# A change to a kernel

A Trainium2 kernel in Tile. Each change is traced through the code before it is run; then its result is given, and at the end why.

## The inputs

The reference program's inputs, by name, type and shape:

~~~text
L0_attn_x: float32 [16, 256, 128]
L0_attn_ln_g: float32 [128]
L0_attn_ln_b: float32 [128]
L0_attn_w_qkv: float32 [1024, 128]
L0_attn_w_out: float32 [128, 512]
L0_ffn_router_w: float32 [128, 8]
L0_ffn_router_b: float32 [8]
L0_ffn_sw1: float32 [128, 256]
L0_ffn_sb1: float32 [256]
L0_ffn_sw2: float32 [256, 128]
L0_ffn_sb2: float32 [128]
L0_ffn_rw1: float32 [8, 128, 256]
L0_ffn_rb1: float32 [8, 256]
L0_ffn_rw2: float32 [8, 256, 128]
L0_ffn_rb2: float32 [8, 128]
L1_attn_ln_w: float32 [128]
L1_attn_ln_b: float32 [128]
L1_attn_uv_w: float32 [640, 128]
L1_attn_uv_b: float32 [640]
L1_attn_gamma: float32 [2, 128]
L1_attn_beta: float32 [2, 128]
L1_attn_w: float32 [127]
L1_attn_o_w: float32 [128, 256]
L1_attn_o_b: float32 [128]
L1_ffn_gate_w: float32 [32, 128]
L1_ffn_gate_bias: float32 [32]
L1_ffn_expert_gate: float32 [32, 64, 128]
L1_ffn_expert_up: float32 [32, 64, 128]
L1_ffn_expert_down: float32 [32, 128, 64]
L1_ffn_shared_gate: float32 [128, 128]
L1_ffn_shared_up: float32 [128, 128]
L1_ffn_shared_down: float32 [128, 128]
~~~

## The kernel

This version passes the check below.

~~~python
import math
from contextlib import ExitStack
import numpy as np
import concourse.bass as bass
import concourse.tile as tile
from concourse import mybir
from concourse.masks import make_identity
from concourse._compat import with_exitstack
F32 = mybir.dt.float32
I32 = mybir.dt.int32
U32 = mybir.dt.uint32
AF = mybir.ActivationFunctionType
ALU = mybir.AluOpType
AX = mybir.AxisListType
PSUM = bass.MemoryType.PSUM
P = 128
B, N, D = 16, 256, 128
T = B * N
G = 512
NG = T // G
NC = G // P
HEADS, DH = 8, 64
E0, H0 = 8, 256
E1, I1 = 32, 64
NGRP = 4
GE = E1 // NGRP
RT = 256
NT0 = 2 * T // RT + E0 - 1
W0 = 2 * H0 + 2
EPS = 1e-5
NEG = -3.4028234663852886e38
TAKEN = -(2.0 ** 127)
ROUTED = 2.5
VEC = {}
for _n, _k in (("ln_g", 1), ("ln_b", 1), ("sb1", 2), ("sb2", 1), ("ln_w1", 1), ("ln_b1", 1),
               ("ub", 2), ("bb", 1), ("bsb", 1), ("g", 2), ("gs", 2), ("be", 2), ("bes", 2), ("ob", 1)):
    VEC[_n] = (sum(k for _, k in VEC.values()), _k)
NVEC = sum(k for _, k in VEC.values())
@with_exitstack
def two_layers(ctx: ExitStack, tc: tile.TileContext, a: dict, out: bass.AP):
    nc = tc.nc
    x_d = a["x"]
    const = ctx.enter_context(tc.tile_pool(name="const", bufs=1))
    keep = ctx.enter_context(tc.tile_pool(name="keep", bufs=NG))
    small = ctx.enter_context(tc.tile_pool(name="small", bufs=4))
    ps = ctx.enter_context(tc.tile_pool(name="ps", bufs=1, space=PSUM))
    rows = ctx.enter_context(tc.tile_pool(name="rows", bufs=2, space=bass.MemoryType.DRAM))
    banks = {"s": 2, "t": 2, "o": 1, "mm": 3}
    turn = [["mm"], 0]
    def bank(tag, name):
        return ps.tile([P, G], F32, tag=tag, name=name, bufs=banks[tag])
    def mm_tile(name):
        tags, n = turn
        turn[1] += 1
        return bank(tags[n % len(tags)], name)
    def acc_tile(name):
        return bank("t", name)
    def load(name, shape, src=None, eng=None, pool=const):
        t = pool.tile(shape, F32, tag=name, name=name)
        (eng or nc.scalar).dma_start(out=t, in_=a[name] if src is None else src)
        return t
    xs = []
    for g in range(NG):
        xg = const.tile([P, NC, D], F32, tag=f"x{g}", name=f"x{g}")
        xs.append(xg)
    x_r = x_d.rearrange("(g c p) d -> g p c d", p=P, c=NC)
    nc.sync.dma_start(out=xs[0], in_=x_r[0])
    vec = load("vec", [P, NVEC])
    first = ExitStack()
    w_a = first.enter_context(tc.tile_pool(name="w_a", bufs=1))
    wv = load("wv", [P, 512], pool=w_a)
    wqk = load("wqk", [P, 512], pool=w_a)
    wqks = load("wqks", [P, 512], pool=w_a)
    cosq = load("cosq", [P, N], pool=w_a, eng=nc.sync)
    sinq = load("sinq", [P, N], pool=w_a, eng=nc.sync)
    cosk = load("cosk", [P, N], pool=w_a, eng=nc.sync)
    sink = load("sink", [P, N], pool=w_a, eng=nc.sync)
    mask = load("mask", [P, 2, N], pool=w_a, eng=nc.sync)
    wo = load("wo", [P, 4, D], pool=w_a)
    rtw = load("rtw", [P, E0])
    rtb = load("rtb", [P, NC, E0], src=a["rtb"].partition_broadcast(P))
    tie0 = load("tie0", [P, E0 * E0], src=a["tie0"].partition_broadcast(P))
    for g in range(1, NG):
        nc.sync.dma_start(out=xs[g], in_=x_r[g])
    upper = load("upper", [P, P])
    steps = load("steps", [P, T // RT], src=a["steps"].partition_broadcast(P))
    tiles = load("tiles", [P, NT0], src=a["tiles"].partition_broadcast(P))
    sw1 = load("sw1", [P, H0])
    sw2 = load("sw2", [P, 2, D])
    rb2 = load("rb2", [E0, D])
    gtw = load("gtw", [P, E1])
    gtb = load("gtb", [P, NC, E1], src=a["gtb"].partition_broadcast(P))
    tieg = load("tieg", [P, NGRP * NGRP], src=a["tieg"].partition_broadcast(P))
    def col(name, i=0):
        at = VEC[name][0] + i
        return vec[:, at : at + 1]
    ident = const.tile([P, P], F32, tag="ident", name="ident")
    make_identity(nc, ident)
    mhalf = const.tile([P, NC], F32, tag="mhalf", name="mhalf")
    nc.gpsimd.memset(mhalf, -0.5)
    ones = const.tile([P, P], F32, tag="ones", name="ones")
    nc.gpsimd.memset(ones, 1.0)
    xn_all = w_a.tile([P, NG * NC, D], F32, tag="xn_all", name="xn_all")
    r2_all = const.tile([P, NG, NC], F32, tag="r2_all", name="r2_all")
    rk_all = const.tile([P, NG * NC, E0], F32, tag="rk_all", name="rk_all")
    pr_all = const.tile([P, NG * NC, E0], F32, tag="pr_all", name="pr_all")
    w0_all = const.tile([P, NG * NC, E0], F32, tag="w0_all", name="w0_all")
    slot_w = const.tile([P, 2, NG * NC], F32, tag="slot_w", name="slot_w")
    slot_at = const.tile([P, 2, NG * NC], U32, tag="slot_at", name="slot_at")
    tile_off = const.tile([P, NT0], I32, tag="tile_off", name="tile_off")
    x_rows = rows.tile([NT0 * RT, D], F32, tag="x_rows", name="x_rows", bufs=1)
    y_rows = rows.tile([NT0 * RT, D], F32, tag="y_rows", name="y_rows", bufs=1)
    def normalise(dst, src, name):
        st = small.tile([P, NC, 6], F32, tag="bst", name=f"bst_{name}")
        mv = small.tile([P, NC, 2], F32, tag="bmv", name=f"bmv_{name}")
        for c in range(NC):
            nc.vector.bn_stats(out=st[:, c, :], in_=src[:, c, :])
        for c in range(NC):
            nc.vector.bn_aggr(out=mv[:, c, :], in_=st[:, c, :])
        ve = small.tile([P, NC], F32, tag="bve", name=f"bve_{name}")
        nc.vector.tensor_scalar(ve, mv[:, :, 1], EPS, None, ALU.add)
        rs = small.tile([P, NC], F32, tag="brs", name=f"brs_{name}")
        nc.gpsimd.tensor_tensor(rs, ve, mhalf, ALU.pow)
        for c in range(NC):
            nc.vector.tensor_scalar(
                dst[:, c, :], src[:, c, :], mv[:, c, 0:1], rs[:, c : c + 1], ALU.subtract, ALU.mult
            )
        return mv[:, :, 1], rs
    def again(r2, var, rs, name):
        ve = small.tile([P, NC], F32, tag="bve2", name=f"bve2_{name}")
        nc.vector.tensor_tensor(ve, rs, rs, ALU.mult)
        nc.vector.tensor_tensor(ve, ve, var, ALU.mult)
        nc.vector.tensor_scalar(ve, ve, EPS, None, ALU.add)
        nc.gpsimd.tensor_tensor(r2, ve, mhalf, ALU.pow)
    def scaled(dst, src, r2):
        for c in range(NC):
            nc.vector.tensor_scalar(dst[:, c, :], src[:, c, :], r2[:, c : c + 1], None, ALU.mult)
    def transposed(src, name):
        t = mm_tile(name)
        for c in range(NC):
            nc.tensor.transpose(t[:, c * P : (c + 1) * P], src[:, c, :], ident)
        return t
    def weights_transposed(w, n, pool, name):
        t = mm_tile(f"{name}_ps")
        for c in range(NC):
            nc.tensor.transpose(t[:n, c * P : (c + 1) * P], w[:, c, :], ident)
        s = pool.tile([n, G], F32, tag=name, name=name)
        nc.vector.tensor_copy(s, t[:n, :])
        return s
    def stored(wT, n, name):
        d = rows.tile([n, G], F32, tag=f"rows{n}", name=f"rows_{name}")
        nc.sync.dma_start(out=d, in_=wT)
        return d
    def before(rank, v, tie, n, name):
        v_o = v.unsqueeze(2).to_broadcast([P, NC, n, n])
        v_i = v.unsqueeze(3).to_broadcast([P, NC, n, n])
        gt = small.tile([P, NC, n, n], F32, tag=f"gt{n}", name=f"gt_{name}", bufs=2)
        eq = small.tile([P, NC, n, n], F32, tag=f"eq{n}", name=f"eq_{name}", bufs=2)
        nc.vector.tensor_tensor(gt, v_o, v_i, ALU.is_gt)
        nc.vector.tensor_tensor(eq, v_o, v_i, ALU.is_equal)
        nc.vector.tensor_tensor(
            eq.rearrange("p c i j -> p c (i j)"),
            eq.rearrange("p c i j -> p c (i j)"),
            tie.unsqueeze(1).to_broadcast([P, NC, n * n]),
            ALU.mult,
        )
        nc.vector.tensor_tensor(gt, gt, eq, ALU.add)
        nc.vector.tensor_reduce(rank, gt, AX.X, ALU.add)
    def route0(g, xnT):
        ps_r = mm_tile(f"rt_{g}")
        ps_r = ps_r[:, : NC * E0].rearrange("p (c e) -> p c e", e=E0)
        for c in range(NC):
            nc.tensor.matmul(ps_r[:, c, :], xnT[:, c * P : (c + 1) * P], rtw, start=True, stop=True)
        yield
        lg = small.tile([P, NC, E0], F32, tag="lg", name=f"lg_{g}")
        nc.vector.tensor_tensor(lg, ps_r, rtb, ALU.add)
        mx = small.tile([P, NC], F32, tag="rmx", name=f"rmx_{g}")
        nc.vector.tensor_reduce(mx, lg, AX.X, ALU.max)
        nc.vector.tensor_tensor(lg, lg, mx.unsqueeze(2).to_broadcast([P, NC, E0]), ALU.subtract)
        pr = pr_all[:, g * NC : (g + 1) * NC, :]
        nc.scalar.activation(pr, lg, AF.Exp)
        yield
        sm = small.tile([P, NC], F32, tag="rsm", name=f"rsm_{g}")
        nc.vector.tensor_reduce(sm, pr, AX.X, ALU.add)
        nc.vector.reciprocal(sm, sm)
        nc.vector.tensor_tensor(pr, pr, sm.unsqueeze(2).to_broadcast([P, NC, E0]), ALU.mult)
        before(rk_all[:, g * NC : (g + 1) * NC, :], pr, tie0, E0, f"r0_{g}")
        yield
    scattered = []
    def places0(wk):
        nch = NG * NC
        fl = lambda t: t.rearrange("p n e -> p (n e)")
        top, sel = (wk.tile([P, nch, E0], F32, tag=f"m{i}", name=f"m{i}", bufs=1) for i in range(2))
        nc.vector.tensor_scalar(fl(sel), fl(rk_all), 2.0, None, ALU.is_lt)
        nc.vector.tensor_scalar(fl(top), fl(rk_all), 0.0, None, ALU.is_equal)
        nc.vector.tensor_tensor(fl(w0_all), fl(sel), fl(pr_all), ALU.mult)
        acc = sel
        for i in range(5):
            k = 1 << i
            nxt = wk.tile([P, nch, E0], F32, tag=f"cum{i % 2}", name=f"cum{i}", bufs=1)
            nc.vector.tensor_copy(nxt[:, :k, :], acc[:, :k, :])
            nc.vector.tensor_tensor(nxt[:, k:, :], acc[:, k:, :], acc[:, : nch - k, :], ALU.add)
            acc = nxt
        ex = wk.tile([P, nch, E0], F32, tag="ex", name="ex", bufs=1)
        nc.vector.tensor_tensor(ex, acc, sel, ALU.subtract)
        pos_ps = mm_tile("pos_ps")[:, : nch * E0]
        nc.tensor.matmul(pos_ps, upper, fl(sel), start=True, stop=False)
        nc.tensor.matmul(pos_ps, ones, fl(ex), start=False, stop=True)
        cnt = mm_tile("cnt_ps")[:, :E0]
        nc.tensor.matmul(cnt, ones, acc[:, nch - 1, :], start=True, stop=True)
        ns = T // RT
        full = wk.tile([P, E0, ns], F32, tag="full", name="full", bufs=1)
        nc.vector.tensor_tensor(
            full, cnt.unsqueeze(2).to_broadcast([P, E0, ns]), steps.unsqueeze(1).to_broadcast([P, E0, ns]), ALU.is_gt
        )
        used = wk.tile([P, E0], F32, tag="used", name="used", bufs=1)
        nc.vector.tensor_reduce(used, full, AX.X, ALU.add)
        low = wk.tile([P, E0, E0], F32, tag="low", name="low", bufs=1)
        nc.vector.tensor_tensor(
            low, used.unsqueeze(1).to_broadcast([P, E0, E0]), tie0.rearrange("p (i j) -> p i j", j=E0), ALU.mult
        )
        begin = wk.tile([P, E0], F32, tag="begin", name="begin", bufs=1)
        nc.vector.tensor_reduce(begin, low, AX.X, ALU.add)
        row0 = wk.tile([P, E0], F32, tag="row0", name="row0", bufs=1)
        nc.vector.tensor_scalar(row0, begin, float(RT), None, ALU.mult)
        pos = wk.tile([P, nch, E0], F32, tag="pos", name="pos", bufs=1)
        nc.vector.tensor_tensor(
            pos, pos_ps.rearrange("p (n e) -> p n e", e=E0), row0.unsqueeze(1).to_broadcast([P, nch, E0]), ALU.add
        )
        nc.vector.tensor_tensor(fl(sel), fl(sel), fl(top), ALU.subtract)
        for s, m in enumerate((top, sel)):
            at = wk.tile([P, nch, E0], F32, tag="at", name=f"at{s}", bufs=1)
            nc.vector.tensor_tensor(at, m, pos, ALU.mult)
            atr = wk.tile([P, nch], F32, tag="atr", name=f"atr{s}", bufs=1)
            nc.vector.tensor_reduce(atr, at, AX.X, ALU.add)
            nc.vector.tensor_copy(slot_at[:, s, :], atr)
        for s, m in enumerate((top, sel)):
            nc.vector.tensor_tensor(m, m, pr_all, ALU.mult)
            nc.vector.tensor_reduce(slot_w[:, s, :], m, AX.X, ALU.add)
        le = wk.tile([P, NT0, E0], F32, tag="le", name="le", bufs=1)
        nc.vector.tensor_tensor(
            le, begin.unsqueeze(1).to_broadcast([P, NT0, E0]), tiles.unsqueeze(2).to_broadcast([P, NT0, E0]), ALU.is_le
        )
        ex_t = wk.tile([P, NT0], F32, tag="ex_t", name="ex_t", bufs=1)
        nc.vector.tensor_reduce(ex_t, le, AX.X, ALU.add)
        nc.vector.tensor_scalar(ex_t, ex_t, -1.0, None, ALU.add)
        off = wk.tile([P, NT0], F32, tag="off", name="off", bufs=1)
        nc.vector.tensor_scalar(off, ex_t, float(P), None, ALU.mult)
        nc.vector.tensor_copy(tile_off, off)
    def scatter0(n):
        for s in range(2):
            ins = nc.gpsimd.indirect_dma_start(
                out=x_rows, out_offset=bass.IndirectOffsetOnAxis(ap=slot_at[:, s, n : n + 1], axis=0),
                in_=xn_all[:, n, :], in_offset=None, bounds_check=NT0 * RT - 1, oob_is_err=True,
            )
            if scattered:
                tc.declare_no_dep(ins.ins, group="places", reason="no two of them write the same row")
            tc.add_to_no_dep_group("places", ins.ins)
            scattered.append(ins)
    yTs, xnTs = [], []
    with first as pa:
        wk = pa.enter_context(tc.tile_pool(name="wkA", bufs=2))
        def routed(g):
            xn = xn_all[:, g * NC : (g + 1) * NC, :]
            again(r2_all[:, g, :], *normalise(xn, xs[g], f"a{g}"), f"b{g}")
            yield
            t = transposed(xn, f"xnT_{g}")
            xnT = keep.tile([P, G], F32, tag="xnT", name=f"xnTs_{g}")
            nc.scalar.copy(xnT, t)
            xnTs.append(xnT)
            yield
            yield from route0(g, xnT)
        xhTs0, vs, oTs, heads = {}, {}, {}, {}
        def prepare(g):
            xh = wk.tile([P, NC, D], F32, tag="xh", name=f"xh_{g}")
            scaled(xh, xn_all[:, g * NC : (g + 1) * NC, :], r2_all[:, g, :])
            yield
            t = transposed(xh, f"xhT_{g}")
            xhT = wk.tile([P, G], F32, tag="xhT", name=f"xhTs_{g}")
            nc.scalar.activation(xhT, t, AF.Identity, bias=col("ln_b"), scale=col("ln_g"))
            xhTs0[g] = xhT
            vs[g] = wk.tile([P, NC, 512], F32, tag="v", name=f"v_{g}")
            yield
        def values(g, c):
            pv = mm_tile(f"pv_{g}_{c}")
            nc.tensor.matmul(pv, xhTs0[g][:, c * P : (c + 1) * P], wv, start=True, stop=True)
            later.append(lambda: nc.scalar.copy(vs[g][:, c, :], pv))
        def over(t):
            return t.unsqueeze(1).to_broadcast([P, 2, N])
        later, turning = [], []
        def rotated(n):
            g, hp = divmod(n, 4)
            h = slice(hp * P, (hp + 1) * P)
            pq = mm_tile(f"pq_{g}_{hp}")
            nc.tensor.matmul(pq, wqk[:, h], xhTs0[g], start=True, stop=True)
            pw = mm_tile(f"pw_{g}_{hp}")
            nc.tensor.matmul(pw, wqks[:, h], xhTs0[g], start=True, stop=True)
            heads[n] = got = []
            def half(what, cs, sn, eng):
                r = wk.tile([P, 2, N], F32, tag=f"rot{what}", name=f"{what}_{g}_{hp}", bufs=3)
                s = wk.tile([P, 2, N], F32, tag="rots", name=f"s{what}_{g}_{hp}", bufs=3)
                nc.vector.tensor_tensor(r, pq.rearrange("p (b n) -> p b n", n=N), over(cs), ALU.mult)
                nc.vector.tensor_tensor(s, pw.rearrange("p (b n) -> p b n", n=N), over(sn), ALU.mult)
                eng.tensor_tensor(r, r, s, ALU.add)
                got.append(r)
            turning.extend((
                lambda: half("q", cosq, sinq, nc.gpsimd), lambda: half("k", cosk, sink, nc.vector)
            ))
        def scores(s):
            q, k = heads[s // 2]
            b = s % 2
            pr = wk.tile([P, 2, 2, N], F32, tag="pr", name=f"p_{s}", bufs=3)
            mx = small.tile([P, 4], F32, tag="amx", name=f"mx_{s}")
            nm = small.tile([P, 4], F32, tag="anm", name=f"nm_{s}")
            sp = [bank("s", f"s_{s}_{h}").rearrange("p (i j) -> p i j", j=N) for h in range(2)]
            for i in range(2):
                for h in range(2):
                    rows = slice(h * DH, (h + 1) * DH)
                    nc.tensor.matmul(
                        sp[h][:, i, :], q[rows, b, i * P : (i + 1) * P], k[rows, b, :], start=True, stop=True
                    )
            for h in range(2):
                for i in range(2):
                    nc.vector.tensor_tensor_reduce(
                        out=pr[:, h, i, :], in0=sp[h][:, i, :], in1=mask[:, i, :], scale=1.0, scalar=NEG,
                        op0=ALU.add, op1=ALU.max, accum_out=mx[:, 2 * h + i : 2 * h + i + 1],
                    )
                nc.vector.tensor_scalar(nm[:, 2 * h : 2 * h + 2], mx[:, 2 * h : 2 * h + 2], -1.0, None, ALU.mult)
            return pr, nm
        def exponentials(s, pr, nm):
            sm = small.tile([P, 4], F32, tag="asm", name=f"sm_{s}")
            for n in range(4):
                row = pr[:, n // 2, n % 2, :]
                nc.scalar.activation(
                    row, row, AF.Exp, bias=nm[:, n : n + 1], scale=1.0, accum_out=sm[:, n : n + 1]
                )
            return sm
        def divided(s, pr, sm):
            nc.vector.reciprocal(sm, sm)
            for n in range(4):
                row = pr[:, n // 2, n % 2, :]
                nc.vector.tensor_scalar(row, row, sm[:, n : n + 1], None, ALU.mult)
        def turned0(s, pr):
            tps = []
            for h in range(2):
                tp = bank("t", f"t_{s}_{h}")
                for j in range(2):
                    for i in range(2):
                        at = j * N + i * P
                        nc.tensor.transpose(tp[:, at : at + P], pr[:, h, i, j * P : (j + 1) * P], ident)
                tps.append(tp)
            return tps
        def evicted(s, tps):
            pT = wk.tile([P, 2, 2, N], F32, tag="pT", name=f"pT_{s}")
            for h in range(2):
                nc.scalar.copy(pT[:, h].rearrange("p j i -> p (j i)"), tps[h])
            return pT
        def attended(s, pT):
            g, (hp, b) = s // 8, divmod(s % 8, 2)
            if s % 8 == 0:
                oTs[g] = wk.tile([P, 4, G], F32, tag="oT", name=f"oT_{g}")
            op = bank("o", f"o_{s}")[:, :N]
            for j in range(2):
                for h in range(2):
                    nc.tensor.matmul(
                        op[h * DH : (h + 1) * DH, :],
                        vs[g][:, 2 * b + j, (2 * hp + h) * DH : (2 * hp + h + 1) * DH],
                        pT[:, h, j, :], start=(j == 0), stop=(j == 1),
                    )
            nc.scalar.copy(oTs[g][:, hp, b * N : (b + 1) * N], op)
        def project(g):
            oT = oTs.pop(g)
            yp = mm_tile(f"y0_{g}")
            for hp in range(4):
                nc.tensor.matmul(yp, wo[:, hp, :], oT[:, hp, :], start=(hp == 0), stop=(hp == 3))
            yT = keep.tile([P, G], F32, tag="yT", name=f"yT_{g}")
            nc.scalar.activation(yT, yp, AF.Identity, bias=col("sb2"))
            yTs.append(yT)
        NS = NG * 8
        sc, pTs, sms = {}, {}, {}
        order = mybir.EngineType
        with tc.manual_schedule(engines={order.PE, order.DVE, order.Activation, order.Pool}):
            routing = {g: routed(g) for g in range(NG)}
            preparing = {g: prepare(g) for g in range(NG)}
            def step(gens, g, n=1):
                if 0 <= g < NG:
                    for _ in range(n):
                        next(gens[g], None)
            step(routing, 0)
            step(preparing, 0, 2)
            rotated(0)
            for f in turning:
                f()
            turning.clear()
            step(routing, 0, 2)
            step(routing, 1)
            step(preparing, 1)
            for c in range(NC):
                values(0, c)
            for f in later:
                f()
            later.clear()
            step(routing, 0, 2)
            step(routing, 1)
            rotated(1)
            for s in range(-2, NS + 1):
                g, r = divmod(s, 8)
                if 0 <= s < NS:
                    tps = turned0(s, sc.pop(s)[0])
                if 0 <= s + 1 < NS:
                    sms[s + 1] = exponentials(s + 1, *sc[s + 1])
                if 0 <= s < NS:
                    pTs[s] = evicted(s, tps)
                for f in later:
                    f()
                later.clear()
                for f in turning:
                    f()
                turning.clear()
                if s < 0:
                    step(routing, 1, 2)
                else:
                    step(routing, 2 * g + 2 + r // 4, (1, 1, 1, 2)[r % 4])
                if r == 0:
                    step(preparing, g + 1)
                if s >= 0 and r == 6:
                    step(preparing, g + 2)
                if 0 <= s + 1 < NS:
                    divided(s + 1, sc[s + 1][0], sms.pop(s + 1))
                if s + 2 < NS:
                    sc[s + 2] = scores(s + 2)
                if s >= 1:
                    attended(s - 1, pTs.pop(s - 1))
                if s % 2 and 2 <= (s + 5) // 2 < NS // 2:
                    rotated((s + 5) // 2)
                if s < 0:
                    continue
                if r == 2 and g:
                    project(g - 1)
                if r in (4, 6) and g + 1 < NG:
                    values(g + 1, r - 4)
                    values(g + 1, r - 3)
                if s == 10:
                    zero = w_a.tile([P, 2 * D], F32, tag="zero", name="zero")
                    nc.gpsimd.memset(zero, 0.0)
                    x_r0 = x_rows.rearrange("(t p c) d -> p t (c d)", p=P, c=2)
                    nc.sync.dma_start(out=x_r0, in_=zero.unsqueeze(1).to_broadcast([P, NT0, 2 * D]))
                if s == 26:
                    places0(wk)
                if 27 <= s < 59:
                    scatter0(s - 27)
            project(NG - 1)
    turn[0] = ["mm", "s", "mm", "o", "mm", "s"]
    late = ctx.enter_context(tc.tile_pool(name="late", bufs=1))
    spread = ctx.enter_context(tc.tile_pool(name="spread", bufs=4))
    uvu = load("uvu", [P, 256], pool=late, eng=nc.sync)
    uvv = load("uvv", [P, 256], pool=late, eng=nc.sync)
    uvb = load("uvb", [P, P], pool=late, eng=nc.sync)
    uvs = load("uvs", [P, P], pool=late, eng=nc.sync)
    vb = load("vb", [P, 256], src=a["vb"].partition_broadcast(P), pool=late, eng=nc.sync)
    cosr = load("cosr", [P, N], pool=late, eng=nc.sync)
    sinr = load("sinr", [P, N], pool=late, eng=nc.sync)
    biasT = load("biasT", [P, 2, N], pool=late, eng=nc.sync)
    ow = load("ow", [P, 2, D], pool=late, eng=nc.sync)
    sg = load("sg", [P, P], pool=late, eng=nc.sync)
    su = load("su", [P, P], pool=late, eng=nc.sync)
    sd = load("sd", [P, D], pool=late, eng=nc.sync)
    with ExitStack() as pb:
        wk = pb.enter_context(tc.tile_pool(name="wkB", bufs=2))
        def shared0(g):
            wT = weights_transposed(w0_all[:, g * NC : (g + 1) * NC], E0, wk, "wT0")
            yp = acc_tile(f"y1_{g}")
            nc.tensor.matmul(yp, rb2, wT, start=True, stop=False)
            for c in range(2):
                hp = mm_tile(f"hs_{g}_{c}")
                nc.tensor.matmul(hp, sw1[:, c * P : (c + 1) * P], xnTs[g], start=True, stop=True)
                h = wk.tile([P, G], F32, tag="hs", name=f"hss_{g}_{c}", bufs=4)
                nc.scalar.activation(h, hp, AF.Gelu, bias=col("sb1", c))
                nc.tensor.matmul(yp, sw2[:, c, :], h, start=False, stop=(c == 1))
            nc.vector.tensor_tensor(yTs[g], yTs[g], yp, ALU.add)
        xr = x_rows.rearrange("(t c p) d -> t p c d", p=P, c=2)
        yr = y_rows.rearrange("(t c p) d -> t p c d", p=P, c=2)
        offs = {}
        def fetched(t):
            if t % 8 == 0:
                n = min(8, NT0 - t)
                got = nc.values_load_multi_w_load_instructions(
                    tile_off[0:1, t : t + n], engines=[mybir.EngineType.SP], min_val=0, max_val=(E0 - 1) * P,
                    skip_runtime_bounds_check_because="a count of comparisons, from 0 to 7, times 128",
                )[1]
                for i in range(n):
                    offs[t + i] = got[i]
            we = wk.tile([P, W0], F32, tag="we", name=f"we_{t}", bufs=6)
            nc.sync.dma_start(out=we, in_=a["ex0"][bass.ds(offs[t], P), :])
            xt = wk.tile([P, 2, D], F32, tag="xt", name=f"xt_{t}", bufs=6)
            ins = nc.sync.dma_start(out=xt, in_=xr[t])
            for sc in scattered:
                tc.add_manual_dep(
                    ins.ins, sc.ins.name, mybir.DependencyInfo(mybir.DependencyClass.Sync, mybir.DependencyReason.DATA),
                    reason="rows from all tokens",
                )
            return we, xt
        def turned(t, we, xt):
            tp = mm_tile(f"xtT_{t}")[:, :RT]
            for c in range(2):
                nc.tensor.transpose(tp[:, c * P : (c + 1) * P], xt[:, c, :], ident)
            xT = wk.tile([P, RT], F32, tag="xT", name=f"xT_{t}", bufs=4)
            nc.vector.tensor_copy(xT, tp)
            return we, xT
        def hidden(t, we, xT):
            hp = mm_tile(f"h0_{t}").rearrange("p (c t) -> p c t", t=RT)
            h = wk.tile([P, 2, RT], F32, tag="h", name=f"h0s_{t}", bufs=4)
            for c in range(2):
                nc.tensor.matmul(hp[:, c, :], we[:, c * P : (c + 1) * P], xT, start=True, stop=True)
            for c in range(2):
                at = 2 * H0 + c
                nc.scalar.activation(h[:, c, :], hp[:, c, :], AF.Gelu, bias=we[:, at : at + 1])
            return we, h
        def down(t, we, h):
            yp = mm_tile(f"yr_{t}")[:, : 2 * D].rearrange("p (c d) -> p c d", d=D)
            for ch in range(2):
                for c in range(2):
                    nc.tensor.matmul(
                        yp[:, ch, :], h[:, c, ch * P : (ch + 1) * P], we[:, H0 + c * D : H0 + (c + 1) * D],
                        start=(c == 0), stop=(c == 1),
                    )
            y = wk.tile([P, 2, D], F32, tag="yt", name=f"yt_{t}", bufs=4)
            nc.vector.tensor_copy(y, yp)
            nc.sync.dma_start(out=yr[t], in_=y)
        for g in range(NG):
            shared0(g)
        stage = [fetched, turned, hidden, down]
        at = [0, 4, 5, 6]
        state = {}
        for t in range(NT0 + at[-1]):
            for f, d in zip(stage, at):
                i = t - d
                if 0 <= i < NT0:
                    state[i] = f(i, *state.get(i, ()))
        eg = load("eg", [P, E1 // 2, P], pool=late, eng=nc.sync)
        eu = load("eu", [P, E1 // 2, P], pool=late, eng=nc.sync)
        ed = load("ed", [P, E1 // 2, D], pool=late, eng=nc.sync)
    with ExitStack() as pc:
        wk = pc.enter_context(tc.tile_pool(name="wkC", bufs=2))
        xn1Ts, xhTs, scs = {}, {}, {}
        def finish0(g):
            yg = wk.tile([P, NC * 2, D], F32, tag="yg", name=f"yg_{g}", bufs=1)
            for c in range(NC):
                for s in range(2):
                    nc.gpsimd.indirect_dma_start(
                        out=yg[:, 2 * c + s, :], out_offset=None, in_=y_rows,
                        in_offset=bass.IndirectOffsetOnAxis(
                            ap=slot_at[:, s, g * NC + c : g * NC + c + 1], axis=0
                        ),
                        bounds_check=NT0 * RT - 1, oob_is_err=True,
                    )
            yield
            t = transposed(yTs[g].rearrange("p (c t) -> p c t", t=P), f"yt_{g}")
            nc.vector.tensor_tensor(xs[g], xs[g], t.rearrange("p (c d) -> p c d", d=D), ALU.add)
            for c in range(NC):
                for s in range(2):
                    nc.vector.scalar_tensor_tensor(
                        xs[g][:, c, :], yg[:, 2 * c + s, :], slot_w[:, s, g * NC + c : g * NC + c + 1],
                        xs[g][:, c, :], ALU.mult, ALU.add,
                    )
            yield
            xn = wk.tile([P, NC, D], F32, tag="xn", name=f"xn1_{g}")
            r2 = small.tile([P, NC], F32, tag="brs2", name=f"brs2_{g}")
            again(r2, *normalise(xn, xs[g], f"c{g}"), f"d{g}")
            nc.gpsimd.tensor_tensor(xs[g], xs[g], xn, ALU.add)
            t = transposed(xn, f"xn1T_{g}")
            xnT = wk.tile([P, G], F32, tag="xn1T", name=f"xn1Ts_{g}")
            nc.scalar.copy(xnT, t)
            xn1Ts[g] = xnT
            yield
            xh = wk.tile([P, NC, D], F32, tag="xh", name=f"xh1_{g}")
            scaled(xh, xn, r2)
            t = transposed(xh, f"xh1T_{g}")
            xhT = wk.tile([P, G], F32, tag="xh1T", name=f"xh1Ts_{g}")
            nc.scalar.activation(xhT, t, AF.Identity, bias=col("ln_b1"), scale=col("ln_w1"))
            xhTs[g] = xhT
            yield
            gl = mm_tile(f"gl_{g}")
            for c in range(NC):
                nc.tensor.matmul(
                    gl[:, c * E1 : (c + 1) * E1], xnT[:, c * P : (c + 1) * P], gtw, start=True, stop=True
                )
            sc = wk.tile([P, NC, E1], F32, tag="sc", name=f"sc_{g}")
            nc.scalar.activation(sc.rearrange("p c e -> p (c e)"), gl[:, : NC * E1], AF.Sigmoid)
            scs[g] = sc
            yield
        def route1(g):
            sc = scs[g]
            ch = small.tile([P, NC, E1], F32, tag="ch", name=f"ch_{g}")
            nc.vector.tensor_tensor(ch, sc, gtb, ALU.add)
            t8 = small.tile([P, NC * NGRP, 8], F32, tag="t8", name=f"t8_{g}")
            chg = ch.rearrange("p c (q e) -> p (c q) e", e=GE)
            for n in range(NC * NGRP):
                nc.vector.max(out=t8[:, n, :], in_=chg[:, n, :])
            gs = small.tile([P, NC, NGRP], F32, tag="gsum", name=f"gs_{g}")
            nc.vector.tensor_tensor(gs.rearrange("p c q -> p (c q)"), t8[:, :, 0], t8[:, :, 1], ALU.add)
            rk = small.tile([P, NC, NGRP], F32, tag="grk", name=f"grk_{g}")
            before(rk, gs, tieg, NGRP, f"r1_{g}")
            nc.vector.tensor_scalar(rk, rk, 2.0, None, ALU.is_lt)
            nc.vector.tensor_tensor(
                chg, chg, rk.rearrange("p c q -> p (c q)").unsqueeze(2).to_broadcast([P, NC * NGRP, GE]), ALU.mult
            )
            nc.vector.tensor_scalar(ch, ch, 0.0, None, ALU.add)
            m8 = small.tile([P, NC, 8], F32, tag="m8", name=f"m8_{g}")
            rp = small.tile([P, NC, E1], F32, tag="rp", name=f"rp_{g}")
            for c in range(NC):
                nc.vector.max(out=m8[:, c, :], in_=ch[:, c, :])
            for c in range(NC):
                nc.vector.match_replace(
                    out=rp[:, c, :], in_to_replace=m8[:, c, :], in_values=ch[:, c, :], imm_value=TAKEN
                )
            w = small.tile([P, NC, E1], F32, tag="w1", name=f"w1_{g}")
            nc.vector.scalar_tensor_tensor(w, rp, TAKEN, sc, ALU.is_equal, ALU.mult)
            sm = small.tile([P, NC], F32, tag="wsm", name=f"wsm_{g}")
            nc.vector.tensor_reduce(sm, w, AX.X, ALU.add)
            nc.vector.tensor_scalar(sm, sm, 1e-20, None, ALU.add)
            nc.vector.reciprocal(sm, sm)
            nc.vector.tensor_tensor(w, w, sm.unsqueeze(2).to_broadcast([P, NC, E1]), ALU.mult)
            nc.vector.tensor_scalar(w, w, ROUTED, None, ALU.mult)
            d = stored(weights_transposed(w, E1, wk, "wT1"), E1, f"r1_{g}")
            got = []
            pairs = d.rearrange("(n two) t -> two n t", two=2)
            for q in range(E1 // 4):
                bc = spread.tile([P, 2, G], F32, tag="bc", name=f"bc1_{g}_{q}")
                for h in range(2):
                    nc.sync.dma_start(
                        out=bc[h * I1 : (h + 1) * I1],
                        in_=pairs[h, 2 * q : 2 * q + 2, :].partition_broadcast(I1),
                    )
                got.append(bc)
            return got
        def gau(g, zp):
            xhT = xhTs[g]
            u = wk.tile([P, 2, G], F32, tag="u", name=f"u_{g}", bufs=1)
            base = []
            for what, w, b in (("b", uvb, col("bb")), ("s", uvs, col("bsb"))):
                pb_ = mm_tile(f"pb{what}_{g}")
                nc.tensor.matmul(pb_, w, xhT, start=True, stop=True)
                t = wk.tile([P, G], F32, tag=f"base{what}", name=f"base{what}_{g}", bufs=1)
                nc.scalar.activation(t, pb_, AF.Silu, bias=b)
                base.append(t)
            v = wk.tile([P, NC, 256], F32, tag="v1", name=f"v1_{g}")
            for c2 in range(NC // 2):
                pv = mm_tile(f"pv1_{g}_{c2}").rearrange("p (c e) -> p c e", e=256)
                for c in range(2):
                    at = (2 * c2 + c) * P
                    nc.tensor.matmul(pv[:, c, :], xhT[:, at : at + P], uvv, start=True, stop=True)
                vv = v[:, 2 * c2 : 2 * c2 + 2, :]
                nc.vector.tensor_tensor(vv, pv, vb.unsqueeze(1).to_broadcast([P, 2, 256]), ALU.add)
                nc.scalar.activation(vv, vv, AF.Silu)
            for e in range(2):
                pu = mm_tile(f"pu_{g}_{e}")
                nc.tensor.matmul(pu, uvu[:, e * P : (e + 1) * P], xhT, start=True, stop=True)
                nc.scalar.activation(u[:, e, :], pu, AF.Silu, bias=col("ub", e))
            qk = []
            for n in range(2):
                r = wk.tile([P, 2, N], F32, tag=f"r1{n}", name=f"r1{n}_{g}")
                s = wk.tile([P, 2, N], F32, tag="r1s", name=f"r1s{n}_{g}")
                rf, sf = (t.rearrange("p b n -> p (b n)") for t in (r, s))
                nc.vector.tensor_scalar(rf, base[0], col("g", n), col("be", n), ALU.mult, ALU.add)
                nc.vector.tensor_scalar(sf, base[1], col("gs", n), col("bes", n), ALU.mult, ALU.add)
                nc.vector.tensor_tensor(r, r, cosr.unsqueeze(1).to_broadcast([P, 2, N]), ALU.mult)
                nc.gpsimd.tensor_tensor(s, s, sinr.unsqueeze(1).to_broadcast([P, 2, N]), ALU.mult)
                nc.gpsimd.tensor_tensor(r, r, s, ALU.add)
                qk.append(r)
            q, k = qk
            gated = wk.tile([P, 2, G], F32, tag="gated", name=f"gated_{g}")
            yield
            kerns = []
            for b in range(2):
                sp = mm_tile(f"s1_{g}_{b}")
                for j in range(2):
                    nc.tensor.matmul(
                        sp[:, j * N : (j + 1) * N], k[:, b, j * P : (j + 1) * P], q[:, b, :], start=True, stop=True
                    )
                kn = wk.tile([P, 2, N], F32, tag="kn", name=f"kn_{g}_{b}")
                kf = kn.rearrange("p j i -> p (j i)")
                nc.vector.scalar_tensor_tensor(
                    kf, sp, 1.0 / math.sqrt(128.0), biasT.rearrange("p j i -> p (j i)"), ALU.mult, ALU.add
                )
                nc.vector.scalar_tensor_tensor(kf, kf, 0.0, kf, ALU.max, ALU.mult)
                kerns.append(kn)
            yield
            for b in range(2):
                op = mm_tile(f"o1_{g}_{b}").rearrange("p (e i) -> p e i", i=N)
                for e in range(2):
                    for j in range(2):
                        nc.tensor.matmul(
                            op[:, e, :], v[:, 2 * b + j, e * P : (e + 1) * P], kerns[b][:, j, :],
                            start=(j == 0), stop=(j == 1),
                        )
                at = slice(b * N, (b + 1) * N)
                nc.vector.tensor_tensor(gated[:, :, at], op, u[:, :, at], ALU.mult)
            yield
            for e in range(2):
                nc.tensor.matmul(zp, ow[:, e, :], gated[:, e, :], start=False, stop=False)
            yield
        def finish1(g, zp):
            z = wk.tile([P, G], F32, tag="z", name=f"z_{g}", bufs=1)
            nc.scalar.activation(z, zp, AF.Identity, bias=col("ob"))
            t = transposed(z.rearrange("p (c t) -> p c t", t=P), f"zt_{g}")
            o = wk.tile([P, NC, D], F32, tag="o", name=f"out_{g}")
            nc.vector.tensor_tensor(o, xs[g], t.rearrange("p (c d) -> p c d", d=D), ALU.add)
            nc.sync.dma_start(out=out.rearrange("(g c p) d -> g p c d", p=P, c=NC)[g], in_=o)
        last = None
        for _ in finish0(0):
            pass
        wT = None
        for g in range(NG):
            xnT = xn1Ts[g]
            zp = acc_tile(f"z_{g}")
            queue = []
            attention = gau(g, zp)
            if g == 0:
                wT = route1(0)
                next(attention)
                next(attention)
            wT_next = None
            coming = finish0(g + 1) if g + 1 < NG else None
            for n in range(-1, E1 // 2):
                wg, wu, wd = (sg, su, sd) if n < 0 else (eg[:, n, :], eu[:, n, :], ed[:, n, :])
                gp = mm_tile(f"g1_{g}_{n}")
                nc.tensor.matmul(gp, wg, xnT, start=True, stop=True)
                up = mm_tile(f"u1_{g}_{n}")
                nc.tensor.matmul(up, wu, xnT, start=True, stop=True)
                h = wk.tile([P, G], F32, tag="h1", name=f"h1_{g}_{n}", bufs=4)
                nc.scalar.activation(h, gp, AF.Silu)
                nc.vector.tensor_tensor(h, h, up, ALU.mult)
                if n >= 0:
                    nc.vector.tensor_tensor(h, h, wT[n // 2][:, n % 2, :], ALU.mult)
                queue.append((wd, h))
                if len(queue) > 2:
                    w, r = queue.pop(0)
                    nc.tensor.matmul(zp, w, r, start=(n == 1), stop=False)
                if n == 0 and last is not None:
                    finish1(*last)
                if n in (2, 5, 8, 11) and not (g == 0 and n < 8):
                    next(attention)
                if n in (-1, 3, 4, 6, 7) and coming is not None:
                    next(coming)
                if n == 9 and g + 1 < NG:
                    wT_next = route1(g + 1)
            for w, r in queue:
                nc.tensor.matmul(zp, w, r, start=False, stop=(r is queue[-1][1]))
            wT = wT_next
            last = (g, zp)
        finish1(*last)
def _tables():
    f = np.float32
    c = {}
    inv = (f(1.0) / (10000.0 ** (np.arange(0, DH, 2) / DH)).astype(f)).astype(f)
    t = np.arange(3 * P, dtype=f)
    ang = (t[:, None] * inv[None, :]).astype(f).astype(np.float64)
    sbase = (np.arange(0, DH, 2) + 0.4 * DH) / (1.4 * DH)
    scale = sbase[None, :] ** ((t[:, None] - 192.0) / 64.0)
    def rows(m):
        return np.ascontiguousarray(np.tile(m.T, (4, 1)).astype(f))
    sign = np.repeat([-1.0, 1.0, -1.0, 1.0], 32)[:, None].astype(f)
    q, k = slice(P, 3 * P), slice(0, 2 * P)
    c["cosq"] = rows(np.cos(ang[q]) * scale[q] * DH ** -0.5)
    c["sinq"] = rows(np.sin(ang[q]) * scale[q] * DH ** -0.5) * sign
    c["cosk"] = rows(np.cos(ang[k]) / scale[k])
    c["sink"] = rows(np.sin(ang[k]) / scale[k]) * sign
    i, j = np.arange(N)[:, None], np.arange(N)[None, :]
    m = np.where(np.abs(i - j) > P, f(NEG), f(0)).astype(f)
    c["mask"] = m.reshape(2, P, N).transpose(1, 0, 2)
    inv = (10000.0 ** (np.arange(64) / 64)).astype(f)
    ang = (np.arange(N, dtype=f)[:, None] * inv[None, :]).astype(f).astype(np.float64)
    c["cosr"] = np.tile(np.cos(ang).T, (2, 1)).astype(f)
    c["sinr"] = np.concatenate([-np.sin(ang).T, np.sin(ang).T]).astype(f)
    c["upper"] = np.triu(np.ones((P, P), f), 1)
    c["steps"], c["tiles"] = np.arange(T // RT, dtype=f) * RT, np.arange(NT0, dtype=f)
    for name, n in (("tie0", E0), ("tieg", NGRP)):
        c[name] = np.tril(np.ones((n, n), f), -1).reshape(-1)
    return {n: np.ascontiguousarray(v, dtype=f) for n, v in c.items()}
def _laid_out(v):
    d = {}
    d["x"] = v["L0_attn_x"].reshape(T, D)
    qk, vv = v["L0_attn_w_qkv"][:512], v["L0_attn_w_qkv"][512:]
    d["wqk"] = qk.T
    d["wqks"] = qk.reshape(HEADS, 2, 32, D)[:, ::-1].reshape(512, D).T
    d["wv"] = vv.T
    d["wo"] = v["L0_attn_w_out"].T.reshape(4, P, D).transpose(1, 0, 2)
    d["rtw"] = v["L0_ffn_router_w"]
    d["rtb"] = np.tile(v["L0_ffn_router_b"], (NC, 1))
    d["sw1"] = v["L0_ffn_sw1"]
    d["sw2"] = v["L0_ffn_sw2"].reshape(2, P, D).transpose(1, 0, 2)
    d["ex0"] = np.concatenate([
        v["L0_ffn_rw1"], v["L0_ffn_rw2"].reshape(E0, 2, P, D).transpose(0, 2, 1, 3).reshape(E0, P, H0),
        v["L0_ffn_rb1"].reshape(E0, 2, P).transpose(0, 2, 1)], axis=2).reshape(E0 * P, W0)
    d["rb2"] = v["L0_ffn_rb2"]
    uw, ub = v["L1_attn_uv_w"], v["L1_attn_uv_b"]
    def swap(m):
        return np.concatenate([m[64:], m[:64]])
    d["uvu"], d["uvv"] = uw[:256].T, uw[256:512].T
    d["uvb"], d["uvs"] = uw[512:].T, swap(uw[512:]).T
    d["vb"] = ub[256:512]
    w = v["L1_attn_w"]
    diagonals = np.concatenate([np.repeat(w[:1], 65), w, w, np.repeat(w[126:], 192)])
    toeplitz = np.lib.stride_tricks.sliding_window_view(diagonals[::-1], N)[::-1]
    d["biasT"] = toeplitz.reshape(2, P, N).transpose(1, 0, 2)
    d["ow"] = v["L1_attn_o_w"].T.reshape(2, P, D).transpose(1, 0, 2)
    d["gtw"] = v["L1_ffn_gate_w"].T
    d["gtb"] = np.tile(v["L1_ffn_gate_bias"], (NC, 1))
    for n, src in (("eg", "expert_gate"), ("eu", "expert_up")):
        d[n] = v["L1_ffn_" + src].reshape(E1 // 2, P, D).transpose(2, 0, 1)
    d["ed"] = v["L1_ffn_expert_down"].reshape(E1 // 2, 2, D, I1).transpose(1, 3, 0, 2).reshape(P, E1 // 2, D)
    d["sg"], d["su"] = v["L1_ffn_shared_gate"].T, v["L1_ffn_shared_up"].T
    d["sd"] = v["L1_ffn_shared_down"].T
    ga, be = v["L1_attn_gamma"], v["L1_attn_beta"]
    cols = {
        "ln_g": v["L0_attn_ln_g"], "ln_b": v["L0_attn_ln_b"], "sb1": v["L0_ffn_sb1"].reshape(2, P),
        "sb2": v["L0_ffn_sb2"], "ln_w1": v["L1_attn_ln_w"],
        "ln_b1": v["L1_attn_ln_b"], "ub": ub[:256].reshape(2, P), "bb": ub[512:], "bsb": swap(ub[512:]),
        "g": ga, "gs": np.stack([swap(r) for r in ga]), "be": be, "bes": np.stack([swap(r) for r in be]),
        "ob": v["L1_attn_o_b"],
    }
    d["vec"] = np.concatenate([cols[n].reshape(-1, P) for n in VEC]).T
    return {n: np.ascontiguousarray(m) for n, m in d.items()}
def kernel(**inputs):
    import concourse.bacc as _bacc
    from concourse.bass_utils import run_bass_kernel_spmd as _run
    arrays = {**_laid_out({n: np.asarray(m) for n, m in inputs.items()}), **_tables()}
    nc = _bacc.Bacc("TRN2", target_bir_lowering=False, num_devices=1)
    given, args = {}, {}
    for name, m in arrays.items():
        given[f"in_{name}_dram"] = m
        args[name] = nc.dram_tensor(f"in_{name}_dram", m.shape, mybir.dt.from_np(m.dtype), kind="ExternalInput").ap()
    got = nc.dram_tensor("out_0_dram", (T, D), F32, kind="ExternalOutput").ap()
    with tile.TileContext(nc) as tc:
        two_layers(tc, args, got)
    r = _run(nc, [given], core_ids=[0])
    return r.results[0]["out_0_dram"].reshape(B, N, D)
~~~

## The check

Each version is built for the chip and then run in the instruction-level simulator with its race detector on. The run must end, and the outputs must be finite and agree with the reference within bounds. A version can fail by a data race, a semaphore race, a deadlock, NaN or inf, wrong values, a read of memory that it has not written, or a refusal by the build. The simulator fills memory that was never written with NaN and refuses most reads of bytes that still belong to an earlier tile. Tile gives a tile its slot at its first write; tiles of one tag take their slots in the order in which the code first writes them, while other ready work may be reordered; a deadlock over slots is found when the kernel is built.

## Change 1, to the kernel above

~~~diff
--- before.py
+++ after.py
@@ -194,6 +194,7 @@
         nc.vector.tensor_scalar(fl(sel), fl(rk_all), 2.0, None, ALU.is_lt)
         nc.vector.tensor_scalar(fl(top), fl(rk_all), 0.0, None, ALU.is_equal)
         nc.vector.tensor_tensor(fl(w0_all), fl(sel), fl(pr_all), ALU.mult)
+        yield
         acc = sel
         for i in range(5):
             k = 1 << i
@@ -201,6 +202,8 @@
             nc.vector.tensor_copy(nxt[:, :k, :], acc[:, :k, :])
             nc.vector.tensor_tensor(nxt[:, k:, :], acc[:, k:, :], acc[:, : nch - k, :], ALU.add)
             acc = nxt
+            if i == 2:
+                yield
         ex = wk.tile([P, nch, E0], F32, tag="ex", name="ex", bufs=1)
         nc.vector.tensor_tensor(ex, acc, sel, ALU.subtract)
         pos_ps = mm_tile("pos_ps")[:, : nch * E0]
@@ -208,6 +211,7 @@
         nc.tensor.matmul(pos_ps, ones, fl(ex), start=False, stop=True)
         cnt = mm_tile("cnt_ps")[:, :E0]
         nc.tensor.matmul(cnt, ones, acc[:, nch - 1, :], start=True, stop=True)
+        yield
         ns = T // RT
         full = wk.tile([P, E0, ns], F32, tag="full", name="full", bufs=1)
         nc.vector.tensor_tensor(
@@ -227,6 +231,7 @@
         nc.vector.tensor_tensor(
             pos, pos_ps.rearrange("p (n e) -> p n e", e=E0), row0.unsqueeze(1).to_broadcast([P, nch, E0]), ALU.add
         )
+        yield
         nc.vector.tensor_tensor(fl(sel), fl(sel), fl(top), ALU.subtract)
         for s, m in enumerate((top, sel)):
             at = wk.tile([P, nch, E0], F32, tag="at", name=f"at{s}", bufs=1)
@@ -234,9 +239,11 @@
             atr = wk.tile([P, nch], F32, tag="atr", name=f"atr{s}", bufs=1)
             nc.vector.tensor_reduce(atr, at, AX.X, ALU.add)
             nc.vector.tensor_copy(slot_at[:, s, :], atr)
+        yield
         for s, m in enumerate((top, sel)):
             nc.vector.tensor_tensor(m, m, pr_all, ALU.mult)
             nc.vector.tensor_reduce(slot_w[:, s, :], m, AX.X, ALU.add)
+        yield
         le = wk.tile([P, NT0, E0], F32, tag="le", name="le", bufs=1)
         nc.vector.tensor_tensor(
             le, begin.unsqueeze(1).to_broadcast([P, NT0, E0]), tiles.unsqueeze(2).to_broadcast([P, NT0, E0]), ALU.is_le
@@ -247,6 +254,7 @@
         off = wk.tile([P, NT0], F32, tag="off", name="off", bufs=1)
         nc.vector.tensor_scalar(off, ex_t, float(P), None, ALU.mult)
         nc.vector.tensor_copy(tile_off, off)
+        yield
     def scatter0(n):
         for s in range(2):
             ins = nc.gpsimd.indirect_dma_start(
@@ -420,7 +428,13 @@
                 if s < 0:
                     step(routing, 1, 2)
                 else:
-                    step(routing, 2 * g + 2 + r // 4, (1, 1, 1, 2)[r % 4])
+                    if s % 4 == 0:
+                        step(routing, s // 4 + 1)
+                    step(routing, s // 4 + 2)
+                if s == 24:
+                    placing = places0(wk)
+                if 24 <= s < 31:
+                    next(placing)
                 if r == 0:
                     step(preparing, g + 1)
                 if s >= 0 and r == 6:
@@ -445,10 +459,8 @@
                     nc.gpsimd.memset(zero, 0.0)
                     x_r0 = x_rows.rearrange("(t p c) d -> p t (c d)", p=P, c=2)
                     nc.sync.dma_start(out=x_r0, in_=zero.unsqueeze(1).to_broadcast([P, NT0, 2 * D]))
-                if s == 26:
-                    places0(wk)
-                if 27 <= s < 59:
-                    scatter0(s - 27)
+                if 30 <= s < 62:
+                    scatter0(s - 30)
             project(NG - 1)
     turn[0] = ["mm", "s", "mm", "o", "mm", "s"]
     late = ctx.enter_context(tc.tile_pool(name="late", bufs=1))
@@ -527,8 +539,7 @@
             y = wk.tile([P, 2, D], F32, tag="yt", name=f"yt_{t}", bufs=4)
             nc.vector.tensor_copy(y, yp)
             nc.sync.dma_start(out=yr[t], in_=y)
-        for g in range(NG):
-            shared0(g)
+        shared0(0)
         stage = [fetched, turned, hidden, down]
         at = [0, 4, 5, 6]
         state = {}
@@ -537,6 +548,8 @@
                 i = t - d
                 if 0 <= i < NT0:
                     state[i] = f(i, *state.get(i, ()))
+        for g in range(1, NG):
+            shared0(g)
         eg = load("eg", [P, E1 // 2, P], pool=late, eng=nc.sync)
         eu = load("eu", [P, E1 // 2, P], pool=late, eng=nc.sync)
         ed = load("ed", [P, E1 // 2, D], pool=late, eng=nc.sync)
~~~

### Trace

1. The hunks in order.
 - Hunks 1-7: `places0` becomes a generator with seven `yield`s: after `w0_all`, inside the cumulative loop at `i == 2`, after the `cnt` matmul, after `pos`, after `slot_at`, after `slot_w`, and after `tile_off`. Its tiles are in `wk` with bufs=1, plus two `mm_tile` banks, `pos_ps` and `cnt`.
 - Hunk 8: the routing pace becomes one step of group s//4+2 per trip, plus one step of group s//4+1 when `s % 4 == 0`. `placing` is created at s=24 and advanced at s=24..30, before `step(preparing, ...)`.
 - Hunk 9: the one-shot `places0(wk)` at s=26 goes, and `scatter0` moves from trips 27..58 to 30..61.
 - Hunks 10-11: `shared0(0)` stays before the expert loop and `shared0(1..7)` moves after it. Tags affected: `t`, `mm`/`s`/`o`, `wT0`, `hs`.

2. Do all routing groups still finish? `routed` needs five advances: normalise; transpose; router matmuls; bias and `Exp`; sum, division and `before`.
 - Group 0 gets 1+2+2 before the loop.
 - Group 1 gets 1+1 before it, then 2 at s=-2 and 2 at s=-1. The extra `next(gens[g], None)` at s=0 is harmless.
 - Group 2 gets s=0,1,2,3 from `step(routing, s // 4 + 2)`, then the fifth at s=4 from `s // 4 + 1` = 2.
 - Group 4, a middle case, gets s=8..11 and s=12.
 - Group 7 gets s=20..23 and s=24.
 - Beyond that, `0 <= g < NG` stops groups 8 and up.
 Every group gets its five.

3. Does `places0` read `rk_all` and `pr_all` before group 7 has written them? At s=24 the text runs `step(routing, 7)` first. That normalises `pr` and calls `before(rk_all[:, 28:32, :], ...)`, and only then comes `next(placing)`. The writers in that step and the readers are both on the vector engine, and Tile records the dependence on the tile. The margin is within a single trip, but the order is right.

4. Can `prepare` outrun normalisation? Its first advance for group k is at s=8(k-2)+6 for k from 2, while normalisation of k is at s=4(k-2). For k=2 that is trip 6 against trip 0; for k=7, trip 46 against trip 20. `r2_all` and `xn_all` are written in time. `xnTs.append` happens in each group's second advance, before the loop for groups 0 and 1 and then at s=1, 5, 9, ..., so the list stays in group order.

5. Generator count: next at s=24 reaches `w0_all`; s=25 does `cum0`, `cum1`, `cum2`; s=26 does i=3,4, `ex` and the three matmuls; s=27 ends at `pos`; s=28 at `slot_at`; s=29 at `slot_w`; s=30 at `tile_off`. That is seven calls and seven yields, so no StopIteration arises and the last line is executed.
 The cumulative copy uses cum0, cum1, cum0, cum1, cum0. At i=2 the slot of `cum0` is taken again after i=1 has read it. At i=3, after the pause, `cum1` is retaken after i=2 read it. `acc` is a local, so it survives the yield.

6. `pos_ps` and `cnt` now stay live from s=26 to s=27. Can the three `mm` banks lock under the written engine order?
 - Recent `mm` tiles are the transpose of `prepare(4)` at s=24, then `pq` and `pw` from `rotated` at s=25.
 - At s=26 the `turning` lambdas read `pq` and `pw` ahead of `next(placing)`, and the s=24 transpose is read by the scalar engine in its own step.
 - `pos_ps` and `cnt` take two banks. Later in s=26, `r == 2 and g` with g=3 gives `project(2)` the third bank. Neither `values` (r in 4, 6) nor `rotated` (odd s) runs there.
 - In s=27, `turned0` uses tag `t`, `scores` uses `s`, `attended` uses `o`. `next(placing)` issues the vector reads of `cnt` and `pos_ps` before `rotated(16)` asks for two more `mm` banks.
 - The vector work between s=26's matmuls and those reads is `divided(27)` and the reductions of `scores(28)`, which need only matmuls issued before `rotated(16)`. No tensor instruction waits on a vector instruction that in turn waits on a later tensor instruction, so there is no cycle.

7. Is the accumulation in `pos_ps` disturbed by the longer life? Its `start=True` and `stop=True` matmuls are adjacent and no yield separates them. The Trainium skill's PSUM page says that a first matmul clears the bits of its own bank and quadrants, not the data. Later matmuls go to other banks while `pos_ps` holds its slot, so the sums survive until read.

8. Routing's own bank `ps_r` is written at s%4==2 and read at s%4==3, as the old steps 3 and 4 were. Only the sum, the division and `before` move to the next trip, and they read `pr_all`, which is a bufs=1 constant and not a rotating slot. `lg` is consumed by `Exp` in the same step.

9. Scatter: trip 30 calls `scatter0(0)` and trip 61 calls `scatter0(31)`, so n covers 0..31, two DMAs each. `slot_at` is complete at s=28. The zero fill of `x_rows` is issued at s=10, and the first scatter is not declared free of it; the declaration covers the group of scatters. All 64 reach `scattered` before `fetched` adds its Sync edges. `xn_all` is in `w_a`, released after trip 64 with those reads tracked.
 `slot_w` reads `top` and `sel` at s=29, after `at` used them at s=28, so the in-place multiply does not spoil the offsets. `begin` persists to s=30 in its own tag.

10. Does moving `shared0` starve a reader or a slot? `yTs[g]` is first read afterwards in `finish0`, textually after `shared0(7)`. `w0_all` is complete at s=24. `wkB` is still open at the new place, so `wT0` and `hs` have their pool.
 The tag rotation: each `shared0` takes three `mm_tile`s, each expert trip in steady state three, against a six-entry list. The loop's phase shifts by 21 mod 6 = 3, so odd and even trips exchange tags; each tag still has a bank and the total count at the end is unchanged.
 Slot chain: `hp` is freed by Gelu, Gelu needs one of four `hs`, `hs` is freed by the matmul into `yp`, and `yp` is freed by the vector add. The two `t` banks then serve `shared0` and later `z_0`, in written order. The expert stages hold no `t` bank, so no ring closes. `yp` accumulates in its own bank from `rb2` to `c == 1`, so interleaved expert matmuls cannot clear it.

11. Weighing: no operand shapes or engines change, and pool sizes keep the same tags. The riskiest new access is the read of `pos_ps` and `cnt` one trip later with two of three banks held; it closes because `next(placing)` at s=27 precedes `rotated(16)`. The second is group 7's last routing step at s=24, closed by its place ahead of `next(placing)`. The forecast is a pass.

Verdict before the run: it passes the check (chance of passing: 94 in 100).

### Result

The version passed the check.

## Why change 1 passed

A near version deadlocked:

~~~text
DeadlockException: Deadlock detected!
Tile pw_4_0_2232 (needed by I-2233, InstMatmult from kernel.py::305) is waiting for a slot of tag 'mm' of pool 'ps' (bufs=3); all of that tag's slots are held by cnt_ps_2202, pos_ps_2199, pq_4_0_2230.
If the tiles on a line above must be live at the same time, raise bufs= for their tag or give some of them another tag.
  line 848, in kernel: with tile.TileContext(nc) as tc:
~~~

From that version to this one:

~~~diff
--- before.py
+++ after.py
@@ -432,7 +432,7 @@
                         step(routing, s // 4 + 1)
                     step(routing, s // 4 + 2)
-                if s == 25:
+                if s == 24:
                     placing = places0(wk)
-                if 25 <= s < 32:
+                if 24 <= s < 31:
                     next(placing)
                 if r == 0:
@@ -460,6 +460,6 @@
                     x_r0 = x_rows.rearrange("(t p c) d -> p t (c d)", p=P, c=2)
                     nc.sync.dma_start(out=x_r0, in_=zero.unsqueeze(1).to_broadcast([P, NT0, 2 * D]))
-                if 31 <= s < 63:
-                    scatter0(s - 31)
+                if 30 <= s < 62:
+                    scatter0(s - 30)
             project(NG - 1)
     turn[0] = ["mm", "s", "mm", "o", "mm", "s"]
~~~

The weak spot is the pause between the matmuls into `pos_ps` and `cnt` (third advance) and their vector reads (fourth): across it two of the three `mm` banks stay held. With `24 <= s < 31` the third advance falls at s=26, where `if s % 2` gives no `rotated` and only `project(2)` takes the last bank, freed by its scalar activation. At s=27 the fourth advance issues the reads before `rotated(16)` asks for two banks.

The near version starts at 25. The matmuls then fall at s=27, and `rotated(16)` runs at the end of that same trip with both banks held. `pq_4_0` takes the third and `pw_4_0` finds none, just as the message lists: `cnt_ps`, `pos_ps`, `pq_4_0`. The `turning` lambdas at s=28 must read `pw_4_0` on the vector engine before `next(placing)` reads `cnt` and `pos_ps`. `manual_schedule` lists DVE and PE, so that order is kept and the ring closes. The rule comes from the code and the message: `banks["mm"]` is 3, and a slot frees only after its readers. The one-shot `places0(wk)` had no pause, so its reads followed its matmuls at once.

On a chip. No chip run of this version is shown, and a pass in the simulator leaves that open.

The trace in hindsight. The forecast was right. Step 6 decided it: matmuls at s=26, reads at s=27 ahead of `rotated(16)`, no vector wait on a later matmul.

One step is false. Step 1 says "Hunks 1-7", "Hunk 8" and "Hunks 10-11"; the diff has ten hunks: 1-6 edit `places0`, 7 the routing pace and `placing`, 8 the scatter trips, 9-10 `shared0`. The seven yields are right, since hunk 5 holds two.

The pass settles, for the simulator, the bank doubt of step 6 and the moved `shared0` of step 10. No step rested on left-out lines.

To carry over. When a function under a fixed engine order is split with yields, list the PSUM tiles live across each yield and check, trip by trip, that other users of that tag fit in the remaining banks before the reads are issued. Shifting the start by one trip can change the parity that kept them apart.
